# A change to a kernel

A Trainium2 kernel in Tile. Each change is traced through the code before it is run; then its result is given, and at the end why.

## The inputs

From the reference program:

~~~python
kernel_name = 'mk_hybrid_d1_jaxref_r4_5aaeb0'
~~~

The reference program's inputs, by name, type and shape:

~~~text
L0_attn_a_x: float32 [2, 2048, 256]
L0_attn_a_w_in: float32 [768, 256]
L0_attn_a_b_in: float32 [768]
L0_attn_a_w_out: float32 [256, 256]
L0_attn_a_b_out: float32 [256]
L0_attn_b_Wq: float32 [256, 256]
L0_attn_b_bq: float32 [256]
L0_attn_b_Wk: float32 [256, 256]
L0_attn_b_bk: float32 [256]
L0_attn_b_Wv: float32 [256, 256]
L0_attn_b_bv: float32 [256]
L0_attn_b_temperature: float32 [16, 1, 1]
L0_ffn_W_fc: float32 [1024, 256]
L0_ffn_W_proj: float32 [256, 1024]
~~~

## The kernel

This version passes the check below.

~~~python
from contextlib import ExitStack
import concourse.bass as bass
import concourse.tile as tile
from concourse import mybir
from concourse.masks import make_identity
from concourse._compat import with_exitstack
F32 = mybir.dt.float32
BF16 = mybir.dt.bfloat16
AF = mybir.ActivationFunctionType
ALU = mybir.AluOpType
AX = mybir.AxisListType
PSUM = bass.MemoryType.PSUM
DRAM = bass.MemoryType.DRAM
P = 128
NB = 2
T = 2048
D = 256
H = 16
DH = 16
F = 1024
EPS = 1e-5
UB = 2
NU = NB * T // (UB * P)
GROUPS = [2] * 7 + [1, 1]
PR, PM, PO = 3, 1, 1
SB, XR, STK, XS, QB = 7, 7, 6, 2, 3
RATIO = 0.56
RATE = (0.43, 1.15), (0.65, 1.5), (0.6, 1.15)
CAP = 0.85, 2.3
LATE = 4, 6, 8
G_NORM, G_T, G_H, G_STAGE, G_LOAD, G_EVAC = 4, 2, 3, 4, 8, 0
LOG = 0
@with_exitstack
def hybrid_kernel(ctx: ExitStack, tc: tile.TileContext, x, wq, wk, wv, bq, bk, bv, wo, bo,
                  Wq, bq2, Wk, bk2, Wv, bv2, temp, wfc, wproj, out):
    nc = tc.nc
    V, S, G, PE = nc.vector, nc.scalar, nc.gpsimd, nc.tensor
    cp = ctx.enter_context(tc.tile_pool(name="const", bufs=1))
    sp = ctx.enter_context(tc.tile_pool(name="s", bufs=1))
    gp = ctx.enter_context(tc.tile_pool(name="g", bufs=1))
    dp = ctx.enter_context(tc.tile_pool(name="d", bufs=1, space=DRAM))
    pr = ctx.enter_context(tc.tile_pool(name="pr", bufs=PR, space=PSUM))
    pm = ctx.enter_context(tc.tile_pool(name="pm", bufs=PM, space=PSUM))
    po = ctx.enter_context(tc.tile_pool(name="po", bufs=PO, space=PSUM))
    ident = cp.tile([P, P], F32, name="ident")
    make_identity(nc, ident)
    mhalf = cp.tile([P, 4], F32, name="mhalf")
    G.memset(mhalf, -0.5)
    def wload(w, n, name, eng=nc.sync):
        k = w.shape[0] // P
        t = cp.tile([P, k, n], F32, name=name)
        eng.dma_start(t, w.rearrange("(k p) n -> p k n", p=P))
        return t
    def colbias(b, name):
        t = cp.tile([P, 2], F32, name=name)
        nc.sync.dma_start(t, b.rearrange("(m p) -> p m", p=P))
        return t
    def rowbias(bs, name):
        t = cp.tile([P, len(bs) * D], F32, name=name)
        for i, b in enumerate(bs):
            nc.sync.dma_start(t[:, i * D:(i + 1) * D], b.partition_broadcast(P))
        return t
    xf = x.rearrange("b t d -> (b t) d")
    of = out.rearrange("b t d -> (b t) d")
    x0 = [sp.tile([P, 2, 4, D], F32, tag="s", bufs=SB, name=f"x0_{i}") for i in range(2)]
    for gl in range(4):
        (nc.sync, S)[gl % 2].dma_start(x0[gl // 2][:, gl % 2], xf[gl * 512:(gl + 1) * 512, :].rearrange(
            "(t p) d -> p t d", p=P))
    wk_s, wq_s = wload(wk, D, "wk_s"), wload(wq, D, "wq_s")
    bk_s, bq_s = colbias(bk, "bk_s"), colbias(bq, "bq_s")
    wv_s = wload(wv, D, "wv_s", S)
    bv_s = rowbias([bv], "bv_s")
    wo_s = wload(wo, D, "wo_s", S)
    bo_s = rowbias([bo], "bo_s")
    wfc_s = wload(wfc, F, "wfc_s", S)
    wproj_s = wload(wproj, D, "wproj_s", S)
    wkv_s = cp.tile([P, 2, 2 * D], F32, name="wkv_s")
    S.dma_start(wkv_s[:, :, 0:D], Wk.rearrange("(k p) n -> p k n", p=P))
    S.dma_start(wkv_s[:, :, D:2 * D], Wv.rearrange("(k p) n -> p k n", p=P))
    wq2_s = wload(Wq, D, "wq2_s", S)
    bkv_s = rowbias([bk2, bv2], "bkv_s")
    bq2_s = colbias(bq2, "bq2_s")
    ntemp = cp.tile([P, H], F32, name="ntemp")
    nc.sync.dma_start(ntemp, temp.rearrange("h a b -> (h a b)").partition_broadcast(P))
    G.tensor_scalar(ntemp, ntemp, -1.0, 1.0, ALU.mult, ALU.mult)
    qk_d = [dp.tile([2, H, 3, DH, T], BF16, name=f"qk_d{b}") for b in range(NB)]
    v_d = dp.tile([NB * T, D], F32, name="v_d")
    st, sb, xrs, hid, ys, made = {}, {}, {}, {}, {}, set()
    at = [None, None]
    hot = [True]
    def vec():
        return V if hot[0] else G
    def add(out, a, b):
        vec().tensor_tensor(out, a, b, ALU.add)
    def rows_of(dram, blk, nb):
        return dram[blk * P:(blk + nb) * P, :].rearrange("(t p) d -> p t d", p=P)
    def norm(X, xh, nb, nm):
        st_ = gp.tile([P, 4, 6], F32, tag="st", bufs=2, name=f"st_{nm}")
        mv = gp.tile([P, 4, 2], F32, tag="mv", bufs=2, name=f"mv_{nm}")
        rs = gp.tile([P, 2, 4], F32, tag="rs", bufs=2, name=f"rs_{nm}")
        for t in range(nb):
            V.bn_stats(st_[:, t, :], X[:, t, :])
        for t in range(nb):
            V.bn_aggr(mv[:, t, :], st_[:, t, :])
        G.tensor_scalar(rs[:, 0, 0:nb], mv[:, 0:nb, 1], EPS, 1.0, ALU.add, ALU.mult)
        G.tensor_tensor(rs[:, 1, 0:nb], rs[:, 0, 0:nb], mhalf[:, 0:nb], ALU.pow)
        G.tensor_scalar(rs[:, 0, 0:nb], mv[:, 0:nb, 0], -1.0, 1.0, ALU.mult, ALU.mult)
        for t in range(nb):
            vec().tensor_scalar(xh[:, t, :], X[:, t, :], rs[:, 0, t:t + 1], rs[:, 1, t:t + 1], ALU.add, ALU.mult)
    def psum(nm):
        return pm.tile([P, 512], F32, tag="pm", name=f"ps_{nm}")
    def early_psum(nm):
        return po.tile([P, 512], F32, tag="po", name=f"ps_{nm}")
    def transposed(xh, xT, nm):
        yield .44, 0, "oc", G_NORM
        ps = psum(f"t{nm}").rearrange("p (c t) -> p c t", c=2)
        for c in range(2):
            for t in range(UB):
                PE.transpose(ps[:, c, t * P:(t + 1) * P], xh[:, t, c * P:(c + 1) * P], ident)
        S.copy(xT, ps)
    def unit_norm(X, nm):
        yield 0, 2.8, "", 0
        xh = gp.tile([P, UB, D], F32, tag="xa", bufs=XS, name=f"xh_{nm}")
        norm(X, xh, UB, nm)
        xT = gp.tile([P, 2, UB * P], F32, tag="xT", bufs=XS, name=f"xT_{nm}")
        yield from transposed(xh, xT, nm)
        return xT
    def split(src, nm, eng):
        parts = gp.tile([P, 3, 512], BF16, tag="parts", bufs=2, name=f"parts_{nm}")
        rem = gp.tile([P, 512], F32, tag="rem", bufs=1, name=f"rem_{nm}")
        eng.tensor_scalar(parts[:, 0, :], src, 1.0, 1.0, ALU.mult, ALU.mult)
        eng.tensor_tensor(rem, src, parts[:, 0, :], ALU.subtract)
        eng.tensor_scalar(parts[:, 1, :], rem, 1.0, 1.0, ALU.mult, ALU.mult)
        eng.tensor_tensor(parts[:, 2, :], rem, parts[:, 1, :], ALU.subtract)
        return parts
    def proj_qk(b, t0, i, m, xT, eng, pool=psum):
        w, bb = ((wk_s, bk_s), (wq_s, bq_s))[i]
        nm = f"qk{b}_{t0}_{m}_{i}"
        for c in range(2):
            yield .86, 3.6 * c, "oc"[c], 0
            if c == 0:
                ps = pool(nm)
            PE.matmul(ps[:, 0:512], w[:, c, m * P:(m + 1) * P], xT[:, c, :], start=(c == 0), stop=(c == 1))
        qf = gp.tile([P, 512], F32, tag="qf", bufs=2, name=f"qf_{nm}")
        S.activation(qf, ps[:, 0:512], AF.Identity, bias=bb[:, m:m + 1])
        parts = split(qf, nm, eng)
        for r in range(3):
            nc.sync.dma_start(qk_d[b][i, m * 8:(m + 1) * 8, r, :, t0 * P:t0 * P + 512], parts[:, r, :])
        made.add((b, t0, i, m))
    def by_unit(nm, xT, w, cost, pool=psum):
        for t in range(UB):
            yield .86, cost * t, "oc"[t], 0
            if t == 0:
                ps = pool(nm)
            for c in range(2):
                PE.matmul(ps[:, t * D:(t + 1) * D], xT[:, c, t * P:(t + 1) * P], w[:, c, :],
                          start=(c == 0), stop=(c == 1))
        return ps
    def plus(ps, bias, nm):
        t = gp.tile([P, UB, D], F32, tag="qf", bufs=2, name=f"pl_{nm}")
        S.copy(t.rearrange("p t d -> p (t d)"), ps)
        add(t, t, bias.unsqueeze(1).to_broadcast([P, UB, D]))
        return t
    def proj_v(b, t0, xT, pool=psum):
        for i in range(2):
            blk = b * (T // P) + t0 + UB * i
            ps = yield from by_unit(f"v{blk}", xT[:, :, i * UB * P:(i + 1) * UB * P], wv_s, 1.2, pool)
            nc.sync.dma_start(rows_of(v_d, blk, UB), plus(ps, bv_s, f"v{blk}"))
            made.add(blk)
    def prep_a(b, t0):
        xT = gp.tile([P, 2, 512], F32, tag="xT4", bufs=1, name=f"xTa_{b}_{t0}")
        for i in range(2):
            yield 0, 2.8, "", 0
            blk = b * (T // P) + t0 + UB * i
            X = gp.tile([P, UB, D], F32, tag="xa", bufs=XS, name=f"xa_{blk}")
            nc.sync.dma_start(X, rows_of(xf, blk, UB))
            norm(X, X, UB, f"a{blk}")
            yield from transposed(X, xT[:, :, i * UB * P:(i + 1) * UB * P], f"a{blk}")
        for i in range(2):
            for m in range(2):
                yield from proj_qk(b, t0, i, m, xT, G)
        yield from proj_v(b, t0, xT)
    def rest_a(xT0):
        for t0 in range(0, 16, 4):
            yield from proj_qk(0, t0, 0, 1, xT0[t0 // 4], G, early_psum)
        for t0 in range(0, 16, 4):
            for m in range(2):
                if (t0, m) != (0, 0):
                    yield from proj_qk(0, t0, 1, m, xT0[t0 // 4], G, early_psum)
            yield from proj_v(0, t0, xT0[t0 // 4], early_psum)
    def row_pair(rows, scale, nm, out=None):
        ma = sp.tile([P, 2, 2], F32, tag="ma", bufs=4, name=f"ma_{nm}")
        s2 = []
        for r, (lhsT, rhs, total) in enumerate(rows):
            s_ = sp.tile([P, T], F32, tag="s", bufs=SB, name=f"s_{nm}_{r}")
            s2.append(s_)
            for hf in range(2):
                ps = pr.tile([P, 1024], F32, tag="pr", name=f"psr_{nm}_{r}_{hf}")
                for c in range(2):
                    at[0] = PE.matmul(ps[:, c * 512:(c + 1) * 512], lhsT,
                                      rhs[:, hf * 1024 + c * 512:hf * 1024 + (c + 1) * 512], start=True, stop=True)
                at[1] = V.tensor_scalar(s_[:, hf * 1024:(hf + 1) * 1024], ps, scale, ma[:, r, 0:1] if hf else None,
                                        ALU.mult, ALU.min, accum_out=ma[:, r, hf:hf + 1])
                if hf == 0:
                    yield
            S.activation(s_, s_, AF.Exp, bias=ma[:, r, 1:2], scale=-1.0, accum_out=total)
            if r == 1 and out:
                out(s2)
            yield
    def load_rep_inner(dst, src):
        nc.sync.dma_start(dst[0:96], src.unsqueeze(0).to_broadcast([2] + list(src.shape)))
        nc.sync.dma_start(dst[96:128], src[0:32])
    def load_rep_outer(dst, src):
        for p, reps in enumerate((3, 3, 2)):
            nc.sync.dma_start(dst[48 * p:48 * p + 16 * reps],
                              src[16 * p:16 * (p + 1)].unsqueeze(0).to_broadcast([reps, 16, src.shape[1]]))
    def attn_a(u0, nu):
        b, t0, nb = u0 * UB // (T // P), u0 * UB % (T // P), nu * UB
        R = gp.tile([P, 4, H], F32, tag="R", bufs=3, name=f"R_{u0}")
        for i in range(nu):
            st[u0 + i] = R[:, i * UB:(i + 1) * UB]
        rows = []
        for h in range(H):
            need([(b, t, 0, h // 8) for t in range(0, 16, 4)] + [(b, t0 // 4 * 4, 1, h // 8)])
            kst = sp.tile([P, T], BF16, tag="stk", bufs=STK, name=f"kst_{u0}_{h}")
            load_rep_inner(kst, qk_d[b][0, h].rearrange("r d t -> (r d) t"))
            qst = sp.tile([P, 512], BF16, tag="qst", bufs=3, name=f"qst_{u0}_{h}")
            load_rep_outer(qst[:, 0:nb * P],
                           qk_d[b][1, h].rearrange("r d t -> (r d) t")[:, t0 * P:(t0 + nb) * P])
            for t in range(nb):
                rows.append((qst[:, t * P:(t + 1) * P], kst, R[:, t, h:h + 1]))
                if len(rows) == 2:
                    yield from row_pair(rows, -0.25, f"a{u0}_{h}_{t}")
                    rows = []
    def post_a(u):
        yield 0, 1.6, "", 0
        blk = u * UB
        need([blk])
        R = st[u]
        ri = gp.tile([P, UB, H], F32, tag="ri", bufs=2, name=f"ri_{u}")
        V.reciprocal(ri, R)
        vec().tensor_tensor(ri, ri, R, ALU.mult)
        o = gp.tile([P, UB, D], F32, tag="xa", bufs=XS, name=f"o_{u}")
        nc.sync.dma_start(o, rows_of(v_d, blk, UB))
        xr = xrs[u] = gp.tile([P, UB, D], F32, tag="xr", bufs=XR, name=f"xr_{u}")
        nc.sync.dma_start(xr, rows_of(xf, blk, UB))
        for t in range(UB):
            ov = o[:, t, :].rearrange("p (h d) -> p h d", d=DH)
            vec().tensor_tensor(ov, ov, ri[:, t, :].unsqueeze(2).to_broadcast([P, H, DH]), ALU.mult)
        posted.add(u)
        oT = gp.tile([P, 2, UB * P], F32, tag="xT", bufs=XS, name=f"oT_{u}")
        yield from transposed(o, oT, f"o{u}")
        ps = yield from by_unit(f"o{u}", oT, wo_s, 2.3)
        add(xr, xr, plus(ps, bo_s, f"o{u}"))
    def ffn_in(u, k, job):
        nm = f"{k}_{u}"
        xT = yield from unit_norm(xrs[u], f"f{nm}")
        h = hid[u] = gp.tile([P, F // P, UB * P], F32, tag=f"h{job.has['h']}", bufs=1, name=f"h_{nm}")
        for f in range(0, F // P, 2):
            for i in range(2):
                yield .86, 1.24 * i, "oc"[i], 0 if f else G_T
                if i == 0:
                    ps = psum(f"h{nm}_{f}")
                for c in range(2):
                    PE.matmul(ps[:, i * 256:(i + 1) * 256], wfc_s[:, c, (f + i) * P:(f + i + 1) * P], xT[:, c, :],
                              start=(c == 0), stop=(c == 1))
            rl = gp.tile([P, 512], F32, tag="rl", bufs=2, name=f"rl_{nm}_{f}")
            S.activation(rl, ps, AF.Relu)
            vec().tensor_tensor(h[:, f:f + 2, :].rearrange("p f t -> p (f t)"), rl, rl, ALU.mult)
    def ffn_out(u, k, job):
        nm, h = f"{k}_{u}", hid[u]
        for t in range(UB):
            for f in range(F // P):
                if f % 2 == 0:
                    flags = "o" if (t, f) == (0, 0) else "c" if (t, f) == (1, 6) else ""
                    yield .86, 0, flags, G_H if flags == "o" else 0
                    if flags == "o":
                        ps = psum(f"y{nm}")
                PE.matmul(ps[:, t * D:(t + 1) * D], h[:, f, t * P:(t + 1) * P], wproj_s[:, f, :],
                          start=(f == 0), stop=(f == F // P - 1))
        y = ys[u] = gp.tile([P, 512], F32, tag=f"y{job.has['k']}", bufs=1, name=f"y_{nm}")
        S.copy(y, ps)
    def spikes(u, k, job):
        nm, y = f"{k}_{u}", ys[u]
        acc, mem, spk = (gp.tile([P, 512], F32, tag=f"{a}{job.has['k']}", bufs=1, name=f"{a}_{nm}")
                         for a in ("acc", "mem", "spk"))
        for i in range(5):
            yield 0, 5.5 if i else 1.5, "", 0 if i else 2
            if i == 0:
                vec().tensor_scalar(acc, y, 1.0, None, ALU.is_gt)
                continue
            before, last = (mem, spk) if i > 1 else (y, acc)
            if hot[0]:
                V.scalar_tensor_tensor(mem, before, 0.9, y, ALU.mult, ALU.add)
            else:
                G.tensor_scalar(mem, before, 0.9, 1.0, ALU.mult, ALU.mult)
                add(mem, mem, y)
            vec().tensor_tensor(mem, mem, last, ALU.subtract)
            vec().tensor_scalar(spk, mem, 1.0, None, ALU.is_gt)
            add(acc, acc, spk)
        yield 0, 1.7, "", 0
        vec().tensor_scalar(acc, acc, 0.2, 1.0, ALU.mult, ALU.mult)
        xv = xrs[u].rearrange("p t d -> p (t d)")
        add(xv, xv, acc)
    def prep_b(u):
        xT = yield from unit_norm(xrs[u], f"b{u}")
        kv_d = []
        for t in range(UB):
            nm = f"b{u}_{t}"
            for c in range(2):
                yield .86, 5.3 * c, "oc"[c], 0 if t else G_T
                if c == 0:
                    ps = psum(f"kv{nm}")
                PE.matmul(ps, xT[:, c, t * P:(t + 1) * P], wkv_s[:, c, :], start=(c == 0), stop=(c == 1))
            kv = gp.tile([P, 512], F32, tag="qf", bufs=2, name=f"kv_{nm}")
            S.copy(kv, ps)
            add(kv, kv, bkv_s)
            hd = (u * UB + t) % H
            vec().tensor_scalar(kv[:, 0:D], kv[:, 0:D], ntemp[:, hd:hd + 1], 1.0, ALU.mult, ALU.mult)
            parts = split(kv, nm, vec())
            kd = dp.tile([2, 3, P, D], BF16, tag="kvd", bufs=12, name=f"kvd_{nm}")
            for i in range(2):
                nc.sync.dma_start(kd[i].rearrange("r p d -> p r d"), parts[:, :, i * D:(i + 1) * D])
            kv_d.append(kd)
        qT = gp.tile([P, 2, UB * P], F32, tag="qT", bufs=QB, name=f"qT_{u}")
        for m in range(2):
            yield .86, 0, "oc"[m], 0
            if m == 0:
                ps = psum(f"q2{u}").rearrange("p (m t) -> p m t", m=2)
            for c in range(2):
                PE.matmul(ps[:, m, :], wq2_s[:, c, m * P:(m + 1) * P], xT[:, c, :], start=(c == 0), stop=(c == 1))
        for m in range(2):
            S.activation(qT[:, m, :], ps[:, m, :], AF.Identity, bias=bq2_s[:, m:m + 1])
        sb[u] = kv_d, qT
    def attn_b(u):
        for t in range(UB):
            yield from attn_b_block(u, t)
    def attn_b_block(u, t):
        kv_d, qT = sb[u]
        xr = xrs[u]
        nm = f"{u}_{t}"
        kst = sp.tile([P, T], BF16, tag="stk", bufs=STK, name=f"kb_{nm}")
        vst = sp.tile([P, T], BF16, tag="stk", bufs=STK, name=f"vb_{nm}")
        rows = kv_d[t].rearrange("i r (d j) c -> i (r d) (j c)", d=DH)
        load_rep_outer(kst, rows[0])
        load_rep_inner(vst, rows[1])
        acc = po.tile([P, 512], F32, tag="po", name=f"po_{nm}")
        rr = sp.tile([P, 2 * 8], F32, tag="rr", bufs=2, name=f"rr_{nm}")
        ri = sp.tile([P, 2 * 8], F32, tag="rri", bufs=2, name=f"rri_{nm}")
        qs = sp.tile([P, 17, DH], F32, tag="qs", bufs=2, name=f"qs_{nm}")
        G.memset(qs[:, 0, :], 0.0)
        qb = qT[:, :, t * P:(t + 1) * P].rearrange("p m (d j) -> p m d j", j=8)
        def outs(j, e2):
            def scaled():
                V.reciprocal(ri[:, 2 * j:2 * j + 2], rr[:, 2 * j:2 * j + 2])
                G.tensor_tensor(qs[:, 2 * j + 1:2 * j + 3, :], qb[:, :, :, j],
                                ri[:, 2 * j:2 * j + 2].unsqueeze(2).to_broadcast([P, 2, DH]), ALU.mult)
            def product(r):
                w = qs[:, 2 * j + r:2 * j + r + 2, :].rearrange("p u d -> p (u d)")
                for c in range(4):
                    ins = PE.matmul(acc[32 * c:32 * (c + 1), :], w, e2[r][:, c * 512:(c + 1) * 512],
                                    start=(j == 0 and r == 0), stop=(j == 7 and r == 1))
                    if c == 0:
                        paced(ins)
            later(LATE[0], scaled)
            later(LATE[1], lambda: product(0))
            later(LATE[2], lambda: product(1))
            if j == 7:
                later(LATE[2] + 1, last)
        def last():
            ob = gp.tile([P, 512], F32, tag="ob", bufs=1, name=f"ob_{nm}")
            S.copy(ob, acc)
            od = dp.tile([DH, T], F32, tag="od", bufs=4, name=f"od_{nm}")
            for c in range(4):
                nc.sync.dma_start(od[:, c * 512:(c + 1) * 512], ob[32 * c + DH:32 * c + 2 * DH, :])
            ot = gp.tile([P, D], F32, tag="ot", bufs=2, name=f"ot_{nm}")
            nc.sync.dma_start(ot, od.rearrange("d (j c) -> (d j) c", c=D))
            add(xr[:, t, :], xr[:, t, :], ot)
            if t == UB - 1:
                start_ffn2(u)
        for j in range(8):
            yield from row_pair([(kst[:, (2 * j + r) * P:(2 * j + r + 1) * P], vst,
                                  rr[:, 2 * j + r:2 * j + r + 1]) for r in range(2)], 1.0,
                                f"b{nm}_{j}", lambda e2, j=j: outs(j, e2))
    def store(u):
        yield 0, 0, "", 0
        nc.sync.dma_start(rows_of(of, u * UB, UB), xrs[u])
        stored.add(u)
    xTh = [gp.tile([P, 2, 2, 512], F32, tag=f"h{i}", bufs=1, name=f"xT0_{i}") for i in range(2)]
    xT0 = [xTh[gl // 2][:, gl % 2] for gl in range(4)]
    def wide(nm):
        return pr.tile([P, 1024], F32, tag="pr", name=f"ps_{nm}")
    for gl in range(4):
        X = x0[gl // 2][:, gl % 2]
        hot[0] = False
        norm(X, X, 4, f"a0_{gl}")
        hot[0] = True
        ps = wide(f"t0_{gl}")
        for c in range(2):
            for t in range(4):
                PE.transpose(ps[:, c * 512 + t * P:c * 512 + (t + 1) * P], X[:, t, c * P:(c + 1) * P], ident)
        S.copy(xT0[gl].rearrange("p c t -> p (c t)"), ps)
        for i in range(2 if gl == 0 else 1):
            for _ in proj_qk(0, 4 * gl, i, 0, xT0[gl], V, wide):
                pass
    hot[0] = False
    half = [0]
    budget = [0, 0]
    bank = [None, 0]
    jobs, due = [], []
    posted, stored, b_done, ready_b = set(), set(), set(), {}
    free = {"x": list(range(XS)), "h": [], "k": [0, 1]}
    spare = {"x": XS - 1, "h": 1, "k": 2}
    class Job:
        def __init__(self, rank, stages, own_bank=False):
            self.rank, self.stages, self.own_bank = rank, stages, own_bank
            self.has, self.gen, self.next, self.last, self.busy = {}, None, None, half[0], False
        def can_take(self, kinds):
            return all(free[k] and (self.rank[0] == 0 or spare[k] > 0) for k in kinds)
        def count(self, k, n):
            if self.rank[0]:
                spare[k] += n
        def peek(self):
            while not self.busy and self.next is None and self.stages:
                if self.gen is None:
                    stage, takes, _, when = self.stages[0]
                    if when and not when() or not self.can_take(takes):
                        return None
                    for k in takes:
                        self.has[k] = free[k].pop(0)
                        self.count(k, -1)
                    self.gen = stage(self)
                self.advance()
            return self.next
        def advance(self):
            self.next, self.busy = None, True
            self.next = next(self.gen, None)
            self.busy = False
            if self.next is None:
                for k in self.stages[0][2]:
                    free[k].append(self.has.pop(k))
                    self.count(k, 1)
                self.gen = None
                self.stages.pop(0)
                self.last = half[0]
        def may(self):
            pe, pool, flags, gap = self.next
            return not (half[0] < self.last + gap or pe and budget[0] <= 0 or pool and budget[1] <= 0
                        or "o" in flags and not self.own_bank and (bank[0] is not None or half[0] < bank[1]))
        def step(self):
            pe, pool, flags, _ = self.next
            budget[0] -= pe
            budget[1] -= pool
            self.last = half[0]
            if not self.own_bank:
                if "o" in flags:
                    bank[0] = self
                if "c" in flags:
                    bank[:] = None, half[0] + G_EVAC
            if at[0] is None:
                self.advance()
            else:
                with tc.issue_after(at[0].ins):
                    self.advance()
    def work(steps=1 << 30):
        going = True
        while going and steps > 0:
            going = False
            for job in sorted(jobs, key=lambda j: j.rank):
                if job.peek() is None:
                    if not job.stages:
                        jobs.remove(job)
                    continue
                if job.may():
                    job.step()
                    steps -= 1
                    going = True
                    break
    def need(what):
        while not all(w in made for w in what):
            saved = list(budget)
            budget[:] = 1e9, 1e9
            half[0] += 100
            if bank[0] is not None:
                bank[0].peek()
                bank[0].step()
            else:
                job = min((j for j in jobs if j.rank[0] == 1), key=lambda j: j.rank)
                if job.peek() is None or not job.may():
                    work(1)
                else:
                    job.step()
            half[0] -= 100
            budget[:] = saved
    def ffn(u, k):
        return [(lambda job: ffn_in(u, k, job), "xh", "x", None),
                (lambda job: ffn_out(u, k, job), "k", "h", None),
                (lambda job: spikes(u, k, job), "", "k", None)]
    def stage2(u):
        def ready(job):
            ready_b[u] = half[0] + G_LOAD
            return iter(())
        jobs.append(Job((0, u), [(lambda job: post_a(u), "x", "x", lambda: u < XR or u - XR in stored)] + ffn(u, 1)
                        + [(lambda job: prep_b(u), "x", "x", lambda: u < QB or u - QB in b_done),
                           (ready, "", "", None)]))
    def start_ffn2(u):
        b_done.add(u)
        jobs.append(Job((2, u), ffn(u, 2) + [(lambda job: store(u), "", "", None)]))
    def early(job):
        yield from rest_a(xT0)
        free["h"] += [0, 1]
    def paced(ins):
        tc.add_manual_dep(ins.ins, at[1].ins.name, mybir.DependencyInfo(
            mybir.DependencyClass.Sync, mybir.DependencyReason.DATA), reason="turn")
    def later(k, f):
        due.append((half[0] + k, f))
    def flush():
        for e in sorted((e for e in due if e[0] <= half[0]), key=lambda e: e[0]):
            due.remove(e)
            e[1]()
    jobs.append(Job((1, 0), [(early, "", "", None)], own_bank=True))
    for t0 in range(0, 16, 4):
        jobs.append(Job((1, 1 + t0), [(lambda job, t0=t0: prep_a(1, t0), "x", "x", None)]))
    starts = [sum(GROUPS[:i]) for i in range(len(GROUPS))]
    a_g = b_u = 0
    gen_a = gen_b = gen = None
    credit = 0
    while b_u < NU:
        if half[0] % 4 == 0:
            if gen_b is None and ready_b.get(b_u, 1 << 30) <= half[0]:
                gen_b = attn_b(b_u)
            if gen_a is None and a_g < len(GROUPS) and (a_g < 3 or starts[a_g - 2] - 1 in posted):
                gen_a = attn_a(starts[a_g], GROUPS[a_g])
            if gen_a is not None and gen_b is not None:
                credit += RATIO
                gen = gen_b if credit >= 1 else gen_a
                credit -= credit >= 1
            else:
                gen = gen_b or gen_a
        if gen is not None and next(gen, 0) == 0:
            if gen is gen_b:
                gen_b = None
                b_u += 1
            else:
                gen_a = None
                for i in range(GROUPS[a_g]):
                    stage2(starts[a_g] + i)
                a_g += 1
            continue
        half[0] += 1
        flush()
        rate = RATE[2 if a_g == 0 else 0 if a_g < len(GROUPS) else 1]
        for i in range(2):
            budget[i] = min(budget[i] + rate[i], CAP[i])
        if LOG:
            print(half[0], "B" if gen is gen_b else "A" if gen_a else "-", a_g, b_u, [(j.rank, j.next, len(j.stages)) for j in jobs], free, [round(x, 1) for x in budget])
        work()
    while due:
        half[0] += 1
        flush()
    hot[0] = True
    while jobs:
        half[0] += 1
        budget[:] = 1e9, 1e9
        work()
_INS = ["x", "wq", "wk", "wv", "bq", "bk", "bv", "wo", "bo", "Wq", "bq2", "Wk", "bk2", "Wv", "bv2", "temp",
        "wfc", "wproj"]
def kernel(L0_attn_a_x, L0_attn_a_w_in, L0_attn_a_b_in, L0_attn_a_w_out, L0_attn_a_b_out, L0_attn_b_Wq,
           L0_attn_b_bq, L0_attn_b_Wk, L0_attn_b_bk, L0_attn_b_Wv, L0_attn_b_bv, L0_attn_b_temperature,
           L0_ffn_W_fc, L0_ffn_W_proj):
    import numpy as np
    import concourse.bacc as bacc
    from concourse.bass_utils import run_bass_kernel_spmd
    w = np.asarray(L0_attn_a_w_in).reshape(H, 3, DH, D)
    b = np.asarray(L0_attn_a_b_in).reshape(H, 3, DH)
    arrays = {
        "x": L0_attn_a_x,
        "wq": w[:, 0].reshape(D, D).T, "wk": w[:, 1].reshape(D, D).T, "wv": w[:, 2].reshape(D, D).T,
        "bq": b[:, 0].reshape(D), "bk": b[:, 1].reshape(D), "bv": b[:, 2].reshape(D),
        "wo": np.asarray(L0_attn_a_w_out).T, "bo": L0_attn_a_b_out,
        "Wq": L0_attn_b_Wq, "bq2": L0_attn_b_bq, "Wk": L0_attn_b_Wk, "bk2": L0_attn_b_bk,
        "Wv": L0_attn_b_Wv, "bv2": L0_attn_b_bv, "temp": L0_attn_b_temperature,
        "wfc": np.asarray(L0_ffn_W_fc).T, "wproj": np.asarray(L0_ffn_W_proj).T,
    }
    nc = bacc.Bacc("TRN2", target_bir_lowering=False, num_devices=1)
    ins, args = {}, []
    for name in _INS:
        a = np.ascontiguousarray(arrays[name])
        ins[f"in_{name}"] = a
        args.append(nc.dram_tensor(f"in_{name}", a.shape, mybir.dt.from_np(a.dtype), kind="ExternalInput").ap())
    args.append(nc.dram_tensor("out_0", (NB, T, D), F32, kind="ExternalOutput").ap())
    with tile.TileContext(nc, schedule_with_timeline_sim=True) as tc:
        hybrid_kernel(tc, *args)
    r = run_bass_kernel_spmd(nc, [ins], core_ids=[0])
    return r.results[0]["out_0"]
~~~

## The check

Each version is built for the chip and then run in the instruction-level simulator with its race detector on. The run must end, and the outputs must be finite and agree with the reference within bounds. A version can fail by a data race, a semaphore race, a deadlock, NaN or inf, wrong values, a read of memory that it has not written, or a refusal by the build. The simulator fills memory that was never written with NaN and refuses most reads of bytes that still belong to an earlier tile. Tile gives a tile its slot at its first write; tiles of one tag take their slots in the order in which the code first writes them, while other ready work may be reordered; a deadlock over slots is found when the kernel is built. The race detector takes semaphore waits and drains, with what follows from them, as order. Queue order serves between TensorE's matmuls and transposes, except in the row-tile case below; on another engine it does not order a compute instruction's write after an earlier compute instruction's read, whatever the distance. It also counts as data races, when nothing orders them, two engines on one PSUM bank and 32-partition quadrant, reads included; two matmuls from different row tiles of one tiling mode into one bank and quadrant; and two Pool instructions in which different Q7 cores both read or both write the same 16 partitions, the cores being counted from each operand's start partition. A wait on an engine's compute instruction covers its earlier compute instructions. Most reads of SBUF or PSUM bytes last written under another tensor's name are refused, padding included.

## Change 1, to the kernel above

~~~diff
--- before.py
+++ after.py
@@ -23,12 +23,12 @@
 NU = NB * T // (UB * P)
 GROUPS = [2] * 7 + [1, 1]
 PR, PM, PO = 3, 1, 1
-SB, XR, STK, XS, QB = 7, 7, 6, 2, 3
-RATIO = 0.56
-RATE = (0.43, 1.15), (0.65, 1.5), (0.6, 1.15)
+SB, XR, STK, XS, QB = 7, 6, 5, 3, 2
+RATIO = 0.62
+RATE = (0.36, 1.15), (0.65, 1.5), (0.6, 1.15)
 CAP = 0.85, 2.3
-LATE = 4, 6, 8
-G_NORM, G_T, G_H, G_STAGE, G_LOAD, G_EVAC = 4, 2, 3, 4, 8, 0
+LATE = 5, 7, 9
+G_NORM, G_T, G_H, G_STAGE, G_LOAD, G_EVAC = 4, 2, 3, 4, 8, 2
 LOG = 0
 @with_exitstack
 def hybrid_kernel(ctx: ExitStack, tc: tile.TileContext, x, wq, wk, wv, bq, bk, bv, wo, bo,
@@ -191,22 +191,22 @@
     def row_pair(rows, scale, nm, out=None):
         ma = sp.tile([P, 2, 2], F32, tag="ma", bufs=4, name=f"ma_{nm}")
         s2 = []
-        for r, (lhsT, rhs, total) in enumerate(rows):
-            s_ = sp.tile([P, T], F32, tag="s", bufs=SB, name=f"s_{nm}_{r}")
-            s2.append(s_)
-            for hf in range(2):
+        for hf in range(2):
+            for r, (lhsT, rhs, total) in enumerate(rows):
+                if hf == 0:
+                    s2.append(sp.tile([P, T], F32, tag="s", bufs=SB, name=f"s_{nm}_{r}"))
+                s_ = s2[r]
                 ps = pr.tile([P, 1024], F32, tag="pr", name=f"psr_{nm}_{r}_{hf}")
                 for c in range(2):
                     at[0] = PE.matmul(ps[:, c * 512:(c + 1) * 512], lhsT,
                                       rhs[:, hf * 1024 + c * 512:hf * 1024 + (c + 1) * 512], start=True, stop=True)
                 at[1] = V.tensor_scalar(s_[:, hf * 1024:(hf + 1) * 1024], ps, scale, ma[:, r, 0:1] if hf else None,
                                         ALU.mult, ALU.min, accum_out=ma[:, r, hf:hf + 1])
-                if hf == 0:
-                    yield
-            S.activation(s_, s_, AF.Exp, bias=ma[:, r, 1:2], scale=-1.0, accum_out=total)
-            if r == 1 and out:
-                out(s2)
-            yield
+                if hf == 1:
+                    S.activation(s_, s_, AF.Exp, bias=ma[:, r, 1:2], scale=-1.0, accum_out=total)
+                if (r, hf) == (1, 1) and out:
+                    out(s2)
+                yield
     def load_rep_inner(dst, src):
         nc.sync.dma_start(dst[0:96], src.unsqueeze(0).to_broadcast([2] + list(src.shape)))
         nc.sync.dma_start(dst[96:128], src[0:32])
~~~

### Trace

1. The diff, in order.
 - `XR` 7 to 6, `STK` 6 to 5, `XS` 2 to 3, `QB` 3 to 2: tags "xr", "stk", "xa", "xT", "qT", and the job pool `free["x"]` and `spare["x"]`.
 - `RATIO`, and `RATE[0]` from 0.43 to 0.36: pacing only.
 - `LATE` 4,6,8 to 5,7,9: when `scaled`, `product` and `last` are traced; tags "s" and "po".
 - `G_EVAC` 0 to 2: the "pm" bank is reopened two halves after a "c" step.
 - `row_pair`: loops swapped to hf outer, r inner; tags "s", "pr", "ma".

2. Space. Before, stk 24576 + xr 14336 + xa and xT 8192 + qT 6144 = 53248 bytes per partition. After, 20480 + 12288 + 12288 + 4096 = 49152. The total shrinks by 4096.

3. `row_pair`. Does each half still see its minimum? The order is now (hf0,r0), (hf0,r1), (hf1,r0), (hf1,r1). `ma[:, r, 0:1]` is written in the hf0 trips and read in the hf1 trip of the same r. Exp reads `ma[:, r, 1:2]` and all of `s_` after hf1. `s2` holds both tiles by the second trip. Each "pr" tile is written and read within one trip. There are still four yields, so `half[0] % 4 == 0` remains a pair boundary. `out(s2)` still runs in the fourth trip, and Tile derives the waits. This closes.

4. `LATE`. Take a B pair traced at halves 4n to 4n+3. `scaled` comes at 4n+8, `product(0)` at 4n+10, `product(1)` at 4n+12, before `next(gen)` of that half. Pairs n, n+1 and n+2 hold six "s" tiles, and `SB` is 7. `paced` ties `product(1)` to the last `tensor_scalar` of pair n+2, whose tile 2n+5 needs only tile 2n-2 gone; that one ends with the `product(0)` traced at 4n+6. For "po", `last` of j=7 is traced at 4n+13, and the next block's first `product(0)` at 4n+14 at the earliest. The single slot changes hands in code order.

5. "stk" at 5. B holds two tiles and A one at any point in code order, so three live tiles fit. "xr" is gated by `u - XR in stored`, "qT" by `u - QB in b_done`; both conditions follow the constants.

6. `XS` = 3. `spare["x"]` is `XS - 1` = 2. A job of rank 1 may take "x" when `spare[k] > 0`. With 1, one `prep_a` job could hold an "x" at a time. With 2, two can. Is every tile of `prep_a` able to exist twice? "xa" has `bufs=XS`. But `xT = gp.tile([P, 2, 512], F32, tag="xT4", bufs=1, ...)` has one slot, held from the job's first `transposed` copy to its last `proj_v` matmul. So the question is whether the next job's first copy can be traced within that span.

7. Jobs J1, J2, J3 have ranks (1,1), (1,5), (1,9). At half 1 the budget is (0.6, 1.15). The early job takes its "o" step, J1 takes "x" and its norm step, pool falls to -1.65, and J2 takes the second "x". J1's first transpose is at half 5. Early then consumes most pool budget. Its total is 38 steps of .86, near 33 PE units, so it ends around half 55 at rate 0.6. J1 outranks J2, so J1's second norm precedes J2's first, and J1's transpose gap expires first. After that J1 always has the next "o" step and wins the bank. J1 against J2 therefore keeps order. J1 finishes around half 80, well before group 0 ends at 128, so no rank 0 job interferes.

8. Now J2 against J3. Near its end J1 is in `proj_v`: two "c" steps cost 1.2 pool each, about four halves apart because of `G_EVAC`, with 1.15 added per half, so pool is near the 2.3 cap. J2 has normed its first half and is waiting for the bank. Let J1's final "c" be at half h.
 - h: pool is about 1.1; J1 returns "x", spare is 1, bank[1] = h+2. J2 is blocked by the bank. J3 takes "x" and its norm step: pool is about -1.7, `last` = h.
 - h+2: PE is positive. J2's first transpose steps, and `S.copy` writes J2's "xT4". bank[1] = h+4. Pool is about 0.6, so J2's second norm steps in the same `work`; J2's `last` = h+2.
 - h+4: J2's second transpose needs h+6 by `G_NORM`. J3's transpose needs h+4, the bank is free and PE is positive. J3 steps.
 The margins are broad: a later J3 norm delays J2's second norm too through the shared pool budget, and J2's gap of 4 is restarted by it.

9. What J3's step traces: four `PE.transpose` calls into a fresh "pm" tile, then `S.copy(xT, ps)` into J3's "xT4". That copy is the tile's first write, so it waits for the release of J2's "xT4". That release needs J2's `proj_qk` and `proj_v` matmuls, and J2's second `transposed` copy, all later in the code. Those need "pm" tiles, with `PM` = 1, first written after J3's. J3's "pm" tile is freed only by the waiting copy. Can reordering open it? Tiles of one tag are first written in code order, so J2's next "pm" tile cannot overtake J3's. The ring is copy J3, slot "xT4", matmuls J2, slot "pm", copy J3.

10. `need` with `G_EVAC` = 2. Inside it, half is h+100 and a "c" step sets the bank to h+102, so a `prep_a` job cannot open again while half is frozen. If group 4 found data unmade, the Python loop could spin. That is a second stall, only possible.

11. Weighing. `row_pair`, the late products and the space close. The slot ring over "xT4" and "pm" follows from the job bookkeeping in Python, independent of timing on the chip, and should be met when the kernel is built. The forecast is a deadlock over slots.

Verdict before the run: it deadlocks (chance of passing: 7 in 100).

### Result

The version deadlocked.

~~~text
DeadlockException: Deadlock detected!
Tile qs_1_0_3677 (needed by I-3678, InstMemset from kernel.py::351) is waiting for a slot of tag 'qs' of pool 's' (bufs=2); all of that tag's slots are held by qs_0_0_2637, qs_0_1_3101.
Tile xr_6_8179 (needed by I-8180, InstDMACopy from kernel.py::246) is waiting for a slot of tag 'xr' of pool 'g' (bufs=6); all of that tag's slots are held by xr_0_1738, xr_1_1755, xr_2_3283, xr_3_3293, xr_4_6459, xr_5_6469.
Tile ps_ta22_1210 (needed by I-1211, InstMatmult from kernel.py::119) is waiting for a slot of tag 'pm' of pool 'pm' (bufs=1); all of that tag's slots are held by ps_ta24_1180.
Tile xa_30_1636 (needed by I-1637, InstDMACopy from kernel.py::176) is waiting for a slot of tag 'xa' of pool 'g' (bufs=3); all of that tag's slots are held by xa_22_1155, xa_26_1186, xa_28_1407.
Tile xTa_1_8_1124 (needed by I-1185, InstTensorCopy from kernel.py::120) is waiting for a slot of tag 'xT4' of pool 'g' (bufs=1); all of that tag's slots are held by xTa_1_4_339.
Tile qst_4_0_3373 (needed by I-3374, InstDMACopy from kernel.py::215) is waiting for a slot of tag 'qst' of pool 's' (bufs=3); all of that tag's slots are held by qst_2_13_2668, qst_2_14_2840, qst_2_15_3048.
If the tiles on a line above must be live at the same time, raise bufs= for their tag or give some of them another tag.
  line 592, in kernel: with tile.TileContext(nc, schedule_with_timeline_sim=True) as tc:
~~~

## Trying a fix

Steps 6 to 9 found it. `xTa_1_8` needs the one "xT4" slot held by `xTa_1_4`, while `ps_ta22` of that older job waits for "pm" held by `ps_ta24`. `XS` = 3 admits `XS - 1` = 2 such jobs; "xT4" must match.

~~~diff
--- before.py
+++ after.py
@@ -169,5 +169,5 @@
             made.add(blk)
     def prep_a(b, t0):
-        xT = gp.tile([P, 2, 512], F32, tag="xT4", bufs=1, name=f"xTa_{b}_{t0}")
+        xT = gp.tile([P, 2, 512], F32, tag="xT4", bufs=XS - 1, name=f"xTa_{b}_{t0}")
         for i in range(2):
             yield 0, 2.8, "", 0
~~~

A rank 1 job keeps its "x" until its last `proj_v` is traced, so at most two `prep_a` tiles overlap and the copy behind `ps_ta24` gets its own slot. The second slot costs 4096 bytes, bringing step 2's total back to 53248, which fitted before. The "qs", "xr" and "qst" lines look like consequences. The remaining risk is a ring hidden behind this one, likely in the later products over "s" or "po". Chance of passing: 85 in 100.

The patched version passed the check.

The run confirms that a second "xT4" slot opens the ring and that nothing hidden behind it fails this check; the patched version was not run on a chip. The patch cures the fault for the check: `XS - 1` slots match the most `prep_a` jobs that can be open together. It adds no order and keeps every line of the change. It gives up the 4096 bytes that the change had saved.

## Why change 1 failed

The rule that decides the case comes from the text of the check: a tile gets its slot at its first write, and tiles of one tag are first written in code order. Before the change "xT4" had one slot too, but `XS` = 2 made `spare["x"]` equal 1. A rank 1 job returns its "x" only after its last use of "xT4" is traced, so one `prep_a` ran at a time.

On a chip. The build stops while the instructions are being ordered, so no program exists and nothing reaches a chip.

The trace in hindsight. The cause was reached. Steps 6, 8 and 9 decided it.

One number in step 8 is false: "about four halves apart because of `G_EVAC`". At rate 0.6 and cap 0.85, after a "c" taken at PE 0.59, the next "o" comes two halves later and its "c" at the third. Three halves still refill pool to the 2.3 cap, so the finding stands.

Recounted and right: 53248, 49152, 38 steps, 128 halves. Step 7's "around half 80" is an estimate, unconfirmed by the message.

Step 10's possible spin was not met. The failing build had already come through the Python loop when the deadlock was raised at the `with tile.TileContext` line. The patched version keeps `G_EVAC` = 2 and the same job bookkeeping.

To carry over. When a constant raises how many jobs may run at once, check every tag whose tiles a job holds across steps and that has fewer slots than the jobs that may hold it at once. Ask whether a job that waits for such a slot can meanwhile hold another shared slot that the holder still needs, as with the PSUM slot here.
